# A change to a kernel

A Trainium2 kernel in raw Bass. Each change is traced through the code before it is run; then its result is given, and at the end why.

## The reference

~~~python
import numpy as np
import jax
import jax.numpy as jnp
def _softmax(x, axis=-1):
    return jax.nn.softmax(x, axis=axis)
def _gelu(x):
    return jax.nn.gelu(x, approximate=True)
def _silu(x):
    return jax.nn.silu(x)
def _sigmoid(x):
    return jax.nn.sigmoid(x)
def _layernorm(x, axis=-1, eps=1e-05):
    m = jnp.mean(x, axis=axis, keepdims=True)
    v = jnp.var(x, axis=axis, keepdims=True)
    return (x - m) / jnp.sqrt(v + eps)
def _scatter_add(tgt, idx, src, axis=0):
    return tgt.at[idx].add(src)
def _segment_sum(src, seg, n):
    return jax.ops.segment_sum(src, seg, n)
kernel_name = 'mk_seq_preln_d1_jaxref_r8_572a75'
def setup_inputs(seed: int=0):
    np.random.seed(seed)
    _w = jnp.asarray
    def _L0_attn_setup():
        import jax, jax.numpy as jnp
        import numpy as np
        D_MODEL = 128
        H = 8
        S = 128
        HD = 128
        LV = 12
        B = 2
        T = 256
        def _level_structure(t, num_levels):
            idx = np.arange(t)
            d = idx[:, None] - idx[None, :]
            lvl = np.where(d <= 0, 0, np.floor(np.log2(np.maximum(d, 1))).astype(np.int64) + 1)
            lvl = np.minimum(lvl, num_levels - 1)
            mask = d >= 0
            return (jnp.asarray(lvl), jnp.asarray(mask))
        key = jax.random.key(seed)
        ks = jax.random.split(key, 8)
        sd = 1.0 / np.sqrt(D_MODEL)
        return {'x': jax.random.normal(ks[0], (B, T, D_MODEL), jnp.float32), 'Wq': jax.random.normal(ks[1], (H * S, D_MODEL), jnp.float32) * sd, 'Wk': jax.random.normal(ks[2], (H * S, D_MODEL), jnp.float32) * sd, 'Wv': jax.random.normal(ks[3], (H * HD, D_MODEL), jnp.float32) * sd, 'Wg': jax.random.normal(ks[4], (H, D_MODEL), jnp.float32) * sd, 'bg': jnp.zeros((H,), jnp.float32), 'Wdl': jax.random.normal(ks[5], (H * LV, D_MODEL), jnp.float32) * sd, 'Lparam': jnp.ones((H, LV), jnp.float32), 'Wo': jax.random.normal(ks[6], (D_MODEL, H * HD), jnp.float32) / np.sqrt(H * HD), 'ln_g': jnp.ones((D_MODEL,), jnp.float32), 'ln_b': jnp.zeros((D_MODEL,), jnp.float32)}
    _L0_attn_in = _L0_attn_setup()
    def _L0_ffn_setup():
        import jax, jax.numpy as jnp
        import numpy as np
        IN_DIM = 128
        OUT_DIM = 128
        NUM_EXPERTS = 8
        TOP_K = 2
        key = jax.random.key(seed)
        ks = jax.random.split(key, 5)
        s = 1.0 / np.sqrt(IN_DIM)
        x = jax.random.normal(ks[0], (4, 256, IN_DIM), dtype=jnp.float32)
        Wg = jax.random.uniform(ks[1], (IN_DIM, NUM_EXPERTS), jnp.float32, -s, s)
        bg = jnp.zeros((NUM_EXPERTS,), jnp.float32)
        We = jax.random.uniform(ks[2], (NUM_EXPERTS, OUT_DIM, IN_DIM), jnp.float32, -s, s)
        be = jax.random.uniform(ks[3], (NUM_EXPERTS, OUT_DIM), jnp.float32, -s, s)
        return {'x': x, 'Wg': Wg, 'bg': bg, 'We': We, 'be': be}
    _L0_ffn_in = _L0_ffn_setup()
    _d = {'L0_attn_x': _L0_attn_in['x'], 'L0_attn_Wq': _L0_attn_in['Wq'], 'L0_attn_Wk': _L0_attn_in['Wk'], 'L0_attn_Wv': _L0_attn_in['Wv'], 'L0_attn_Wg': _L0_attn_in['Wg'], 'L0_attn_bg': _L0_attn_in['bg'], 'L0_attn_Wdl': _L0_attn_in['Wdl'], 'L0_attn_Lparam': _L0_attn_in['Lparam'], 'L0_attn_Wo': _L0_attn_in['Wo'], 'L0_attn_ln_g': _L0_attn_in['ln_g'], 'L0_attn_ln_b': _L0_attn_in['ln_b'], 'L0_ffn_Wg': _L0_ffn_in['Wg'], 'L0_ffn_bg': _L0_ffn_in['bg'], 'L0_ffn_We': _L0_ffn_in['We'], 'L0_ffn_be': _L0_ffn_in['be']}
    _x0 = _d['L0_attn_x']
    _d['L0_attn_x'] = jax.random.normal(jax.random.fold_in(jax.random.key(seed), 1), (8, 1024, 128), dtype=_x0.dtype)
    del _x0
    return _d
def reference(L0_attn_x, L0_attn_Wq, L0_attn_Wk, L0_attn_Wv, L0_attn_Wg, L0_attn_bg, L0_attn_Wdl, L0_attn_Lparam, L0_attn_Wo, L0_attn_ln_g, L0_attn_ln_b, L0_ffn_Wg, L0_ffn_bg, L0_ffn_We, L0_ffn_be):
    def _L0_attn_ref(x, Wq, Wk, Wv, Wg, bg, Wdl, Lparam, Wo, ln_g, ln_b):
        import jax, jax.numpy as jnp
        import numpy as np
        D_MODEL = 128
        H = 8
        S = 128
        HD = 128
        LV = 12
        B = 2
        T = 256
        def _level_structure(t, num_levels):
            idx = np.arange(t)
            d = idx[:, None] - idx[None, :]
            lvl = np.where(d <= 0, 0, np.floor(np.log2(np.maximum(d, 1))).astype(np.int64) + 1)
            lvl = np.minimum(lvl, num_levels - 1)
            mask = d >= 0
            return (jnp.asarray(lvl), jnp.asarray(mask))
        b, t, _ = x.shape
        q = (x @ Wq.T).reshape(b, t, H, S)
        k = (x @ Wk.T).reshape(b, t, H, S)
        v = (x @ Wv.T).reshape(b, t, H, HD)
        g = -jax.nn.softplus(x @ Wg.T + bg)
        dl = (x @ Wdl.T).reshape(b, t, H, LV)
        lam = jax.nn.softplus(dl + Lparam[None, None])
        G = jnp.cumsum(g, axis=1)
        lvl, mask = _level_structure(t, LV)
        scale = 1.0 / np.sqrt(S)
        scores = jnp.einsum('bthd,bshd->bhts', q, k) * scale
        Gh = G.transpose(0, 2, 1)
        logdecay = Gh[:, :, :, None] - Gh[:, :, None, :]
        logdecay = jnp.where(mask[None, None], logdecay, -jnp.inf)
        decay = jnp.exp(logdecay)
        lvl_oh = jax.nn.one_hot(lvl, LV, dtype=x.dtype)
        lamw = jnp.einsum('bthl,tsl->bhts', lam, lvl_oh)
        A = scores * decay * lamw
        y = jnp.einsum('bhts,bshd->bthd', A, v).reshape(b, t, H * HD)
        out = y @ Wo.T + x
        mu = out.mean(-1, keepdims=True)
        var = out.var(-1, keepdims=True)
        return (out - mu) * jax.lax.rsqrt(var + 1e-05) * ln_g + ln_b
    def _L0_ffn_ref(x, Wg, bg, We, be):
        import jax, jax.numpy as jnp
        import numpy as np
        IN_DIM = 128
        OUT_DIM = 128
        NUM_EXPERTS = 8
        TOP_K = 2
        gate = jax.nn.softmax(x @ Wg + bg, axis=-1)
        topk_vals, topk_idx = jax.lax.top_k(gate, TOP_K)
        onehot = jax.nn.one_hot(topk_idx, NUM_EXPERTS, dtype=gate.dtype)
        gate_sparse = jnp.einsum('bsk,bske->bse', topk_vals, onehot)
        gate_sparse = gate_sparse / jnp.sum(gate_sparse, axis=-1, keepdims=True)
        y = jnp.einsum('bsi,eoi->bseo', x, We) + be[None, None, :, :].transpose(0, 1, 2, 3)
        out = jnp.einsum('bseo,bse->bso', y, gate_sparse)
        return out
    x = L0_attn_x
    x = x + _L0_attn_ref(_layernorm(x, axis=-1), L0_attn_Wq, L0_attn_Wk, L0_attn_Wv, L0_attn_Wg, L0_attn_bg, L0_attn_Wdl, L0_attn_Lparam, L0_attn_Wo, L0_attn_ln_g, L0_attn_ln_b)
    x = x + _L0_ffn_ref(_layernorm(x, axis=-1), L0_ffn_Wg, L0_ffn_bg, L0_ffn_We, L0_ffn_be)
    return x
_drawn_inputs = setup_inputs
def setup_inputs(seed=0):
    import zlib
    import numpy as np
    out = dict(_drawn_inputs(seed))
    spreads = {'L0_attn_bg': (0.0, 0.345),
     'L0_attn_Lparam': (1.0, 0.2),
     'L0_attn_ln_g': (1.0, 0.2),
     'L0_attn_ln_b': (0.0, 0.1),
     'L0_ffn_bg': (0.0, 0.1)}
    factors = {'L0_ffn_be': 2.931}
    for name, (base, spread) in spreads.items():
        noise = np.random.default_rng([zlib.crc32(name.encode()), seed]).standard_normal(out[name].shape)
        drawn = base * np.exp(spread * noise) if base else spread * noise
        out[name] = jnp.asarray(drawn.astype(out[name].dtype))
    for name, factor in factors.items():
        out[name] = (out[name] * factor).astype(out[name].dtype)
    return out
~~~

## The kernel

This version passes the check below. Parts that the changes do not touch are left out, as marked.

~~~python
from contextlib import ExitStack
import numpy as np
import concourse.bass as bass
from concourse import mybir
P = 128
B, T, D = 8, 1024, 128
H = 8
LV = 12
E = 8
NC = T // P
NH = B * H
NLV = 11
LOW = 8
HIGH = NLV - LOW
TA = P // (2 * LOW)
NTA = P // TA
TB = 16
NTB = P // TB
KB = 2 * HIGH * TB
HF = P // 2
NLOG = LV * H + H
SCALE = 1.0 / np.sqrt(np.float32(P))
EPS = 1e-5
FLOOR = -60000.0
F32 = mybir.dt.float32
F32R = mybir.dt.float32r
F16 = mybir.dt.float16
BF16 = mybir.dt.bfloat16
# ... lines 29 to 35 stand in the diff
for _j in range(NC):
    for _lo in (0, T // 2):
        _a = max(_j * P, _lo)
        if _a < _lo + T // 2:
            GROUPS.append((_j, _a, _lo + T // 2))
NG = len(GROUPS)
UNITS = [[(0, 0, 8)], [(1, 1, 7)], [(2, 2, 6)], [(4, 4, 4), (5, 5, 3)], [(3, 3, 5)]]
NU = len(UNITS)
# ... lines 44 to 55 stand in the diff
    out = np.zeros((P, NCONST), np.float32)
    row = np.arange(P)
    s = np.arange(P)[None, None, :]
    def put(name, a):
        lo, hi = CONST[name]
        a = a.reshape(a.shape[0], -1)
        out[:a.shape[0], lo:hi] = a
    l_a, q_a = (row // 2 % LOW)[:, None, None], (row // (2 * LOW))[:, None, None]
    t_a = np.arange(NTA)[None, :, None] * TA + q_a
    put("ma0", (s <= t_a) & (level(t_a - s) == l_a))
    put("ma1", (s > t_a) & (level(P + t_a - s) == l_a))
    rb = np.arange(KB)
    l_b, q_b = (rb // 2 % HIGH + LOW)[:, None, None], (rb // (2 * HIGH))[:, None, None]
    t_b = np.arange(NTB)[None, :, None] * TB + q_b
    for d in (1, 2, 4):
# ... lines 71 to 77 stand in the diff
    out[:, CONST["first"][0]:CONST["first"][1]] = E - np.arange(E)
    return out
def program(nc, x, Wq, Wk, Wv, Wg, bg, Wdl, Lparam, Wo, ln_g, ln_b, fWg, fbg, fWe, fbe, masks, table, out):
    m_dram = nc.dram_tensor("m_scratch", [H, P, 2, P], F32, kind="Internal").ap()
    n_dram = nc.dram_tensor("n_scratch", [H // 2, P, 2, 2, P], F32, kind="Internal").ap()
    ea_dram = nc.dram_tensor("ea_scratch", [B, H * LOW, 2, T], F16, kind="Internal").ap()
    eb_dram = nc.dram_tensor("eb_scratch", [B, H * HIGH, 2, T], F16, kind="Internal").ap()
    with ExitStack() as outer:
        def sb(name, shape, dt=F32):
# ... lines 87 to 94 stand in the diff
        wet_lo = sb("wet_lo", [P, E * P], F32R)
        fwg2 = sb("fwg2", [P, 2 * E], F32R)
        wcat_hi = sb("wcat_hi", [P, NLOG], F32R)
        wcat_lo = sb("wcat_lo", [P, NLOG], F32R)
        def c(name, rows_=P):
            return cst[0:rows_, CONST[name][0] - NMASK:CONST[name][1] - NMASK]
# ... lines 101 to 107 stand in the diff
NA = LAG + 1
Q_U, NV = 2, 4
# ... lines 110 to 114 left out
HC = NC // 2
# ... lines 116 to 121 left out
U_AT = {0: 0, 3: 1, 5: 2, 7: 3, 10: 4}
Q_AT = {7: 0, 20: 1}
# ... lines 124 to 129 stand in the diff
           220: [('EL', 0)], 230: [('H', 2)], 233: [('H', 3)], 234: [('EL', 1)], 244: [('H', 4)], 257: [('H', 5)],
           264: [('H', 6)], 278: [('H', 7)], 286: [('H', 8)], 301: [('H', 9)], 316: [('H', 10)],
# ... lines 132 to 152 left out
LAST_TAKER = {"Y": (ACT_MORE, "y"), "T": (DVE_MORE, "t_low"), "Z": (DVE_MORE, "z"), "G": (DVE_MORE, "sums"),
              "EL": (DVE_MORE, "l_low"), "X": (DVE_MORE, "x_low"), "L": (DVE_MORE, "gate"), "H": (DVE_MORE, "up")}
def slot_pieces(n, place):
# ... lines 156 to 158 left out
    if place in Q_AT and 0 < n < NH - 1:
        out.append((("q", n + 1, Q_AT[place]), base + [k for k in Q_OUT if Q_OUT[k] == Q_AT[place]][0]))
    if n % 2 and place in V_AT and n + 1 < NH:
        out.append((("v", (n + 1) // 2, V_AT[place]), base + [k for k in V_LOW if V_LOW[k] == V_AT[place]][0]))
    for kind, i in PE_MORE.get(4 * NG * h + place, ()):
        table, name = LAST_TAKER[kind]
        at = 4 * NG * H * b + [k for k in table if (name, i) in table[k]][0]
        if kind in TOKEN_PIECES and b + 1 < B:
            out.append(((kind, b + 1, i), at))
        if kind not in TOKEN_PIECES and b:
            out.append(((kind, b - 1, i), at))
# ... lines 170 to 179 left out
_order += [p for _n in range(NH) for _g in range(4 * NG) for p in slot_pieces(_n, _g)]
_order += [(p, 4 * NH * NG + _i) for _i, p in enumerate(LAST_PIECES)]
for _p, _at in _order:
    _k = 0 if _until[0] < _until[1] else 1
    AUX_AT[_p] = (len(AUX_AT), _k, _count[_k])
# ... lines 185 to 191 stand in the diff
            return ctx.enter_context(nc.sbuf_tensor(name, shape, dt))
        def pb(name, shape):
            return ctx.enter_context(nc.psum_tensor(name, shape, F32))
        def sem(name):
            return ctx.enter_context(nc.semaphore(name))
# ... lines 197 to 200 left out
        ra = [sb(f"ra{k}", [P, NTA, TA, NC], F16) for k in range(2)]
# ... lines 202 to 233 left out
        gl = [sb(f"gl{k}", [P, NC, E]) for k in range(8)]
        gm = [sb(f"gm{k}", [P, NC]) for k in range(6)]
        yt = late[:, 0, :]
        def first_use(at, n, rows_=P):
            return w_all[0:rows_, at:at + n]
# ... lines 239 to 245 stand in the diff
        be_t, wsum, shift_e = (first_use(W1 + 2 * WD + i * E, E) for i in range(3))
        be8 = first_use(W1 + 2 * WD + 4 * E, P, E)
        we_v = we.rearrange("p (e c) -> p e c", e=E)
        wcr = first_use(W1 + 4 * WD, P, NLOG)
        row1 = first_use(W1 + 4 * WD + P, NLOG + 2 * P + E, 1)
# ... lines 251 to 263 left out
        mask_in, n_in = sem("mask_in"), sem("n_in")
        s_qk, s_vo, s_we, s_cst, s_ones = (sem(n) for n in ("s_qk", "s_vo", "s_we", "s_cst", "s_ones"))
        s_lw, s_row, s_exp = sem("s_lw"), sem("s_row"), sem("s_exp")
        s_consts, s_m, s_wot, s_wotc, s_n, s_wet = (sem(n) for n in ("s_consts", "s_m", "s_wot", "s_wotc", "s_n", "s_wet"))
# ... lines 268 to 274 stand in the diff
        aux_full, aux_free = sem("aux_full"), [sem(f"aux_free{k}") for k in range(2)]
        t = {k: sem(f"t_{k}") for k in ("x_in st mv ve rs sh xn0 xn1 hi abs exp ln lam g lamc sums run bias lnl ell el_hi "
                                        "el_lo stored").split()}
        e = {k: sem(f"e_{k}") for k in ("x_in xb st1 mv1 ve1 rs1 r0 r1 x1 st2 mv2 ve2 rs2 ms2 sh2 x20 x21 hi gate gexp gates "
                                        "chain total last h_full h_act h_chain side").split()}
        out_done = [sem(f"out_done{f}") for f in range(2)]
        RA_IN, RB_IN, EL = TA * 16, TB * 16, 4 * 16
        lng = rows[:, NLOG:NLOG + P]
        lnb = rows[:, NLOG + P:NLOG + 2 * P]
        fb = rows[:, NLOG + 2 * P:NLOG + 2 * P + E]
# ... lines 285 to 298 left out
        def tiles_of(part):
            return slice(0, NC) if part is None else halves[part]
        def upto(b, part):
            return 2 * b + (2 if part is None else part + 1)
        def parts(part):
            return 2 if part is None else 1
        def over(row, n, tiles):
            return row[:, None, :].broadcast_to([P, tiles, n])
        def over_experts(col):
            return col[:, :, None].broadcast_to([P, NC, E])
# ... lines 309 to 312 left out
        def store_el_part(eng, b, part):
            src = (elt_hi, elt_lo)[part]
            eng.dma_start(ea_dram[b, :, part], src[0:NA_ROWS, :]).then_inc(t["stored"], 16)
            eng.dma_start(eb_dram[b, :, part], src[NA_ROWS:NE_ROWS, :]).then_inc(t["stored"], 16)
# ... lines 317 to 331 left out
        def mean_var(dve, b, part, stats, mv, ve, s_st, s_mv, s_ve):
            tiles = tiles_of(part)
            base = b * MEAN_VAR + (MEAN_VAR if part else 0)
            even, odd = stats[:, tiles, 1], stats[:, tiles, 4]
            dve.wait_ge(s_st, NC * b + tiles.stop)
            dve.tensor_tensor(mv[:, 1, tiles], even, odd, ALU.add).then_inc(s_mv, 1)
            dve.tensor_tensor(mv[:, 2, tiles], even, odd, ALU.subtract).then_inc(s_mv, 1)
            dve.tensor_tensor(mv[:, 3, tiles], stats[:, tiles, 2], stats[:, tiles, 5], ALU.add).then_inc(s_mv, 1)
            dve.wait_ge(s_mv, base + 3)
            dve.tensor_scalar(mv[:, 0, tiles], mv[:, 1, tiles], -0.5, None, ALU.mult).then_inc(s_mv, 1)
            dve.scalar_tensor_tensor(mv[:, 4, tiles], mv[:, 2, tiles], 0.25, mv[:, 2, tiles], ALU.mult,
                                     ALU.mult).then_inc(s_mv, 1)
            dve.tensor_scalar(mv[:, 5, tiles], mv[:, 3, tiles], 1.0 / D, EPS, ALU.mult, ALU.add).then_inc(s_mv, 1)
            dve.wait_ge(s_mv, base + MEAN_VAR)
            dve.tensor_tensor(ve[:, tiles], mv[:, 4, tiles], mv[:, 5, tiles], ALU.add).then_inc(s_ve, parts(part))
        def pool_mean_var(pool, b, stats, mv, ve, s_st, s_mv, s_ve):
# ... lines 348 to 352 left out
            pool.tensor_scalar(mv[:, 0, :], mv[:, 1, :], -0.5, None, ALU.mult).then_inc(s_mv, 1)
            pool.tensor_scalar(mv[:, 5, :], mv[:, 3, :], 1.0 / D, EPS, ALU.mult, ALU.add).then_inc(s_mv, 1)
# ... lines 355 to 357 left out
            pool.tensor_tensor(mv[:, 4, :], mv[:, 2, :], mv[:, 2, :], ALU.mult).then_inc(s_mv, 1)
            pool.wait_ge(s_mv, base + MEAN_VAR)
            pool.tensor_tensor(ve[:, :], mv[:, 4, :], mv[:, 5, :], ALU.add).then_inc(s_ve, 2)
        def apply(eng, b, i0, dst, src, rs, sh, s_sh, s_dst):
            eng.wait_ge(s_sh, 2 * b + i0 // HC + 1)
            for i in range(i0, i0 + 2):
                eng.tensor_scalar(dst[:, i, :], src[:, i, :], rs[:, i:i + 1], sh[:, i:i + 1],
                                  ALU.mult, ALU.add).then_inc(s_dst, 1)
# ... lines 366 to 369 left out
        with nc.Block() as block:
            @block.sync
            def _(sp):
# ... lines 373 to 382 left out
                def load_levels(n):
                    if n >= 2:
                        sp.wait_ge(l_mm, NU * (n - 1))
                    sp.wait_ge(t["stored"], EL * (n // H + 1))
                    load_ra(sp, n, range(TA))
# ... lines 388 to 397 left out
                def load_m(n):
                    wait_full(sp, ("q", n - 2, 1))
                    sp.dma_start(mt[n % 2][:, :, :].bitcast(F32), m_dram[n % H]).then_inc(m_in[n % 2], 16)
                def load_n(p):
# ... lines 402 to 404 left out
                    for i in range(2):
                        sp.dma_start(nt[:, :, i, :].bitcast(F32),
                                     n_dram[p % (H // 2), :, :, 1 - i if swap else i, :]).then_inc(n_in, 16)
# ... lines 408 to 414 left out
                def store_weights(n):
                    if n == 0:
                        sp.dma_start(m_dram.rearrange("h c k n -> c h (k n)"),
                                     m_two[:, :, :, :].rearrange("c h k n -> c h (k n)")).then_inc(s_mst, 16)
                    else:
                        for part in range(2):
                            for i in range(2):
                                sp.dma_start(n_dram[:, :, part, i].rearrange("g c n -> c g n"),
# ... lines 423 to 429 stand in the diff
                sp.dma_start(per_head(wv), Wv.rearrange("(h e) c -> e h c", h=H)).then_inc(s_vo, 16)
                sp.dma_start(per_head(we), fWe.rearrange("e o c -> o e c")).then_inc(s_we, 16)
                sp.dma_start(mask[:, :], masks).then_inc(mask_in, 16)
# ... lines 433 to 445 left out
                sp.wait_ge(zeroed, 4)
                load_ra(sp, 0, range(TA // 2))
                load_rb(sp, 0, range(HALF_B, TB))
                load_ra(sp, 1, range(TA))
# ... lines 450 to 457 left out
                for n in range(NH):
# ... lines 459 to 486 left out
            def _(pool):
# ... lines 488 to 493 left out
                def deviation(b, part, ve, rs, s_ve, s_rs):
                    tiles = tiles_of(part)
                    pool.wait_ge(s_ve, upto(b, part))
                    pool.tensor_tensor(rs[:, tiles], ve[:, tiles], mhalf[:, tiles], ALU.pow).then_inc(s_rs, parts(part))
                    pool.wait_ge(s_rs, upto(b, part))
                def token_deviation(b):
                    deviation(b, None, t_ve, t_rs, t["ve"], t["rs"])
                    pool.tensor_tensor(t_sh[:, :], t_mv[:, 0, :], t_rs[:, :], ALU.mult).then_inc(t["sh"], 2)
                def first_deviation(b, part):
                    deviation(b, part, e_ve1, e_rs1, e["ve1"], e["rs1"])
                def second_deviation(b, part):
                    deviation(b, part, e_ve2, e_rs2, e["ve2"], e["rs2"])
                    tiles = tiles_of(part)
                    pool.tensor_tensor(e_sh2[:, tiles], e_mv2[:, 0, tiles], e_rs2[:, tiles], ALU.mult).then_inc(e["ms2"], parts(part))
                    pool.wait_ge(e["ms2"], upto(b, part))
                    pool.tensor_scalar(e_sh2[:, tiles], e_sh2[:, tiles], 1.0, None, ALU.add).then_inc(e["sh2"], parts(part))
                def first_apply(b, i0):
                    for i in range(i0, i0 + 2):
                        pool.tensor_scalar(yn[:, i, :], yn[:, i, :], e_mv1[:, 0, i:i + 1], e_rs1[:, i:i + 1],
                                           ALU.add, ALU.mult).then_inc(e["r0"], 1)
                def scale_y(b, f):
                    pool.wait_ge(e["r0"], NC * b + (f + 1) * HC)
                    pool.tensor_tensor(yn[:, halves[f], :], yn[:, halves[f], :], over(lng, P, HC), ALU.mult).then_inc(e["r1"], 1)
# ... lines 517 to 568 left out
                        if kind == "total" and b:
                            total(b - 1, i)
                pool.memset(ones, 1.0).then_inc(s_ones, 1)
                pool.memset(minus, -1.0).then_inc(s_ones, 1)
                pool.memset(mhalf[:, :], -0.5).then_inc(ready, 1)
                for k in range(2):
                    pool.memset(ra[k][:, :, :, :], 0.0).then_inc(zeroed, 1)
                    pool.memset(rb[k][:, :, :, :], 0.0).then_inc(zeroed, 1)
                pool.wait_ge(ready, 2)
                token_deviation(0)
                for i0 in range(HC, NC, 2):
                    token_apply(pool, 0, i0)
                for n in range(NH):
                    b, h = divmod(n, H)
                    for place in range(4 * NG):
                        if place % 4 == 1 and place // 4 in SPLIT:
                            low_a(n, place // 4)
                        if n == NH - 1 and place in LAST_XB:
# ... lines 587 to 596 left out
            def _(act):
                def exps(n, u):
                    k = n % 2
                    b, h = divmod(n, H)
                    act.wait_ge(l_mm, n * NU + u + 1)
# ... lines 602 to 604 left out
                    for d, i0, cnt in UNITS[u]:
                        l_tiles = l_region(n, u)[:, :, slot * HF:(slot + cnt) * HF].rearrange("p f (c i) -> p f c i", i=cnt)
                        slot += cnt
                        for i in range(i0, i0 + cnt):
                            for dd in (range(d, i + 1) if d == 5 else (d,)):
                                j = i - dd
                                last = act.activation(
                                    w[k][:, W_AT[j] + dd, :].rearrange("p (f c) -> p f c", f=2),
                                    l_tiles[:, :, :, i - i0], ACT.Exp,
                                    bias=bias[b % 2][:, h, BIAS_AT[dd] + j:BIAS_AT[dd] + j + 1])
                    last.then_inc(w_done, 1)
# ... lines 616 to 631 left out
                def token_high(b, f):
# ... lines 633 to 635 left out
                    act.activation(xt_hi[b % 2][:, f * HALF:(f + 1) * HALF], bank(("T", b, f)), ACT.Copy).then_inc(t["hi"], 1)
# ... lines 637 to 672 left out
                def high_x2(b, f):
                    wait_full(act, ("X", b, f))
                    act.activation(x2t_hi[:, f * HALF:(f + 1) * HALF], bank(("X", b, f)), ACT.Copy).then_inc(e["hi"], 1)
# ... lines 676 to 712 left out
                for at, n, src in ((0, LV * H, Lparam.rearrange("(a h) l -> a (h l)", a=1)),
# ... lines 714 to 716 left out
                                   (NLOG + 2 * P, E, fbg.rearrange("(a h) -> a h", a=1))):
                    act.dma_start(row1[0:1, at:at + n], src).then_inc(s_row, 16)
# ... lines 719 to 735 left out
                act.wait_ge(zeroed, 4)
                load_ra(act, 0, range(TA // 2, TA))
# ... lines 738 to 744 stand in the diff
                act.wait_ge(s_wetc, 2)
                for n in range(NH):
                    b, h = divmod(n, H)
                    for place in range(4 * NG):
# ... lines 749 to 751 left out
                        if place % 4 == 2 and g in U_AT and n + 1 < NH:
                            exps(n + 1, U_AT[g])
                        if n % 2 and place in V_HIGH and n + 1 < NH:
# ... lines 755 to 762 left out
                act.wait_ge(a_done, NH * NG)
# ... lines 764 to 770 left out
            def _(dve):
# ... lines 772 to 779 left out
                def low_v(p, u):
# ... lines 781 to 783 left out
                    dve.wait_ge(v_full_done, len(FULL) * p + sum(2 * k + 1 in FULL_KEYS for k in range(u + 1)))
# ... lines 785 to 798 left out
                def weigh(n, g):
                    j, t0, t1 = GROUPS[g]
                    at = W_AT[j] + t0 // P - j
                    if n == 0 and g == 0:
# ... lines 803 to 812 stand in the diff
                        dve.wait_ge(s_mst, 16)
                        dve.wait_ge(s_nst, 64)
# ... lines 815 to 826 left out
                def token_low(b, f):
                    piece = ("T", b, f)
                    cols = slice(f * HALF, (f + 1) * HALF)
                    dve.wait_ge(t["hi"], 2 * b + f + 1)
                    dve.tensor_tensor(xt_lo[b % 2][:, cols], bank(piece), xt_hi[b % 2][:, cols].bitcast(F32),
                                      ALU.subtract).then_inc(freed(piece), 1)
                def add_biases(b, f):
                    piece = ("Z", b, f)
                    wait_full(dve, piece)
                    dve.tensor_tensor(z[:, halves[f], :], bank(piece)[:, 0:HC * NLOG].rearrange("p (i n) -> p i n", i=HC),
                                      over(rows[:, 0:NLOG], NLOG, HC), ALU.add).then_inc(freed(piece), 1)
# ... lines 838 to 841 left out
                def guard(b):
                    dve.wait_ge(t["lam"], 2 * (b + 1))
                    dve.tensor_scalar(gd[:, :, :], z[:, :, LV * H:NLOG], -1.0, None, ALU.mult).then_inc(t["g"], 1)
                    dve.tensor_scalar(z[:, :, 0:NE_ROWS], z[:, :, 0:NE_ROWS], 1e-19, None, ALU.max).then_inc(t["lamc"], 1)
                by_head = sums[:, :, :, :].rearrange("p k i h -> p k h i")
                def take_sums(b):
# ... lines 848 to 853 left out
                    dve.tensor_scalar(bias[k][:, :, 0:NC], by_head[:, 0], -1.0, -FLOOR, ALU.mult, ALU.min).then_inc(t["bias"], 1)
# ... lines 855 to 875 left out
                def low_logs(b, f):
                    piece = ("EL", b, f)
                    for part, (r0, r1, q) in enumerate(EL_ROWS):
                        dve.wait_ge(t["el_hi"], b * 4 + f * 2 + part + 1)
                        dve.tensor_tensor(permuted(elt_lo, r0, r1, q, f),
                                          bank(piece)[r0:r1, :].rearrange("r (i t q) -> r q t i", q=q, i=HC),
                                          permuted(elt_hi, r0, r1, q, f),
                                          ALU.subtract).then_inc(freed(piece) if part else t["el_lo"], 1)
# ... lines 884 to 888 left out
                def last_sums(f):
                    b = B - 1
                    tiles = range(f * HC, (f + 1) * HC)
                    for i in tiles:
                        dve.scalar_tensor_tensor(yn[:, i, :], yn[:, i, :], e_mv1[:, 0, i:i + 1], lng, ALU.add,
                                                 ALU.mult).then_inc(e["r0"], 1)
# ... lines 895 to 930 left out
                def low_x2(b, f):
                    piece = ("X", b, f)
                    cols = slice(f * HALF, (f + 1) * HALF)
                    dve.wait_ge(e["hi"], 2 * b + f + 1)
                    dve.tensor_tensor(x2t_lo[:, cols], bank(piece), x2t_hi[:, cols].bitcast(F32),
                                      ALU.subtract).then_inc(freed(piece), 1)
                def gates(b, step):
# ... lines 938 to 965 left out
                    if step == 3:
# ... lines 967 to 970 left out
                        dve.tensor_tensor(gl[0][:, :, :], gl[1][:, :, :], over_experts(gm[0]), ALU.mult).then_inc(e["gates"], 1)
                        dve.wait_ge(e["gates"], b + 1)
                def add_up(b, hh):
# ... lines 974 to 980 left out
                    for acc, k, need in turns:
# ... lines 982 to 985 left out
                        if (f, k) == (0, 3):
                            ins = dve.tensor_scalar(acc[:, i, :], bank(piece)[:, k * P:(k + 1) * P], gl[0][:, i, ex:ex + 1],
                                                    None, ALU.mult)
                        else:
                            ins = dve.scalar_tensor_tensor(acc[:, i, :], bank(piece)[:, k * P:(k + 1) * P],
                                                           gl[0][:, i, ex:ex + 1], acc[:, i, :], ALU.mult, ALU.add)
                        ins.then_inc(freed(piece) if last else e["chain"], 1)
                def more(b, place):
                    for kind, i in DVE_MORE.get(place, ()):
# ... lines 995 to 1020 left out
                        if kind == "gate" and b:
                            gates(b - 1, i)
# ... lines 1023 to 1032 stand in the diff
                wait_full(dve, ("C", 0, 0))
                pc = bank(("C", 0, 0))
                dve.tensor_copy(wcr_t[:, 0:LV * H].rearrange("p (l h) -> p l h", h=H),
                                pc[:, 0:LV * H].rearrange("p (h l) -> p l h", h=H)).then_inc(s_cat, 1)
                dve.tensor_copy(be_t, pc[:, NLOG:NLOG + E]).then_inc(s_cat, 1)
# ... lines 1038 to 1045 left out
                dve.tensor_copy(rows[:, 0:LV * H].rearrange("p (l h) -> p l h", h=H),
                                pr[:, 0:LV * H].rearrange("p (h l) -> p l h", h=H)).then_inc(s_rows, 1)
                dve.tensor_copy(rows[:, LV * H:], pr[:, LV * H:NLOG + 2 * P + E]).then_inc(freed(("R", 0, 0)), 1)
# ... lines 1049 to 1056 left out
                dve.tensor_copy(fwg2[:, 0:E], fwg).then_inc(s_fwg, 1)
                dve.wait_ge(s_fwg, 1)
                dve.tensor_tensor(fwg2[:, E:], fwg, fwg2[:, 0:E].bitcast(F32), ALU.subtract).then_inc(s_fwg, 1)
                dve.wait_ge(s_m, 1)
                dve.tensor_scalar(m_two[:, :, 0, :].bitcast(F32R), per_head(pm[:, :]), float(SCALE), None, ALU.mult).then_inc(s_hi, 1)
# ... lines 1062 to 1065 left out
                dve.scalar_tensor_tensor(m_two[:, :, 1, :].bitcast(F32R), per_head(pm[:, :]), float(SCALE), m_two[:, :, 0, :], ALU.mult,
# ... lines 1067 to 1080 left out
                dve.scalar_tensor_tensor(shift_e, wsum, -1.0, be_t, ALU.mult, ALU.add).then_inc(s_wes, 1)
                dve.wait_ge(s_wes, 2)
                dve.scalar_tensor_tensor(we_v, shift_e[:, :, None].broadcast_to([P, E, P]), 1.0 / D, we_v, ALU.mult,
# ... lines 1084 to 1088 left out
                dve.wait_ge(s_wetc, 1)
                dve.tensor_tensor(wet_lo[:, :], pt, wet_hi[:, :].bitcast(F32), ALU.subtract).then_inc(s_wetc, 1)
                for u in range(2, NV):
# ... lines 1092 to 1102 stand in the diff
                            low_v((n + 1) // 2, V_LOW[place])
                        if n and n % 2 == 0 and place + 4 * NG in V_LOW:
                            low_v(n // 2, V_LOW[place + 4 * NG])
# ... lines 1106 to 1124 left out
                for step in range(4):
                    gates(B - 1, step)
# ... lines 1127 to 1130 left out
            def _(pe):
                def three(o, a_hi, a_lo, hi, lo):
                    pe.matmul(o, a_hi, hi, start=True, stop=False)
                    pe.matmul(o, a_hi, lo, start=False, stop=False)
                    return pe.matmul(o, a_lo, hi, start=False, stop=True)
                def unit(n, u):
# ... lines 1137 to 1141 left out
                    if n:
                        pe.wait_ge(w_done, n * NU + u)
                    elif u >= 2:
                        pe.wait_ge(w_done, u - 1)
# ... lines 1146 to 1150 left out
                    def mm(f, o, lhsT, rhs):
                        r = pe.matmul(o, lhsT, rhs, start=not started[f], stop=True, skip_group_check=True)
                        started[f] = True
                        return r
                    for d, i0, cnt in UNITS[u]:
                        l_bank = [l_region(n, u)[:, f, slot * HF:(slot + cnt) * HF].rearrange("p (c i) -> p c i", i=cnt)
                                  for f in range(2)]
                        if d <= 1:
                            for tb in range(NTA):
# ... lines 1160 to 1169 stand in the diff
                                last = mm(f, l_bank[f][:, at:at + TB, :], m(f"mb{d}", KB)[:, tb * P:(tb + 1) * P],
                                          rb[k][:, tb, :, i0:i0 + cnt])
                        if d in (3, 5):
                            for f in range(2):
                                last = mm(f, l_bank[f], m("m9" if d == 3 else "m10", KB),
# ... lines 1175 to 1177 left out
                    last.then_inc(l_mm, 1)
# ... lines 1179 to 1190 left out
                def residual(b, f):
                    if b:
                        pe.wait_ge(y_done, 2 * (b - 1) + f + 1)
                    else:
                        pe.wait_ge(w_done, NU)
                    o = o_ps[:, f * HALF:(f + 1) * HALF]
                    pe.matmul(o, identr[:, :], xt_lo[b % 2][:, f * HALF:(f + 1) * HALF], start=True, stop=True,
# ... lines 1198 to 1303 left out
                def last_experts(hh):
                    i, f = divmod(hh, 2)
                    if hh == 0:
                        pe.wait_ge(w_done, NH * NU)
# ... lines 1308 to 1338 left out
                def turn_level_weights():
                    o = claim(("C", 0, 0))
                    pe.transpose(o[:, 0:NLOG], wcr, c("ident")[0:NLOG, 0:NLOG])
                    pe.transpose(o[:, NLOG:NLOG + E], be8, c("ident")[0:E, 0:E]).then_inc(aux_full, 1)
                def spread_rows():
                    o = claim(("R", 0, 0))
                    fb_at = NLOG + 2 * P
                    pe.matmul(o[:, 0:fb_at + E], ones[0:1, :], row1, start=True, stop=True, skip_group_check=True)
                    pe.matmul(o[:, fb_at:fb_at + E], minus, fwg, start=False, stop=True,
# ... lines 1348 to 1354 left out
                def turn_out_weights():
                    pe.wait_ge(s_vo, 32)
                    for h in range(H):
                        cols = slice(h * P, (h + 1) * P)
                        last = pe.transpose(pt[:, cols], wo[:, cols], c("ident"))
# ... lines 1360 to 1367 left out
                def turn_expert_weights():
                    pe.wait_ge(s_wes, 3)
                    for k in range(E):
                        cols = slice(k * P, (k + 1) * P)
                        last = pe.transpose(pt[:, cols], we[:, cols], c("ident"))
                    last.then_inc(s_wet, 1)
# ... lines 1374 to 1380 stand in the diff
                pe.wait_ge(s_row, 16 * 6)
                spread_rows()
# ... lines 1383 to 1395 left out
                    query(0, u)
                pe.wait_ge(mask_in, 16)
# ... lines 1398 to 1404 stand in the diff
                        turn_expert_weights()
                    if u < 2:
# ... lines 1407 to 1414 left out
                for n in range(NH):
                    for place in range(4 * NG):
# ... lines 1417 to 1421 left out
                        if place % 4 == 2 and n + 1 < NH and g in U_AT:
                            unit(n + 1, U_AT[g])
                        for (kind, at, i), _ in slot_pieces(n, place):
                            piece(kind, at, i)
                for g in range(NG - LAG, NG):
                    values(NH - 1, g)
                    if g == NG - LAG:
                        turn_y(B - 1, 0)
                pe.wait_ge(a_done, NH * NG)
# ... lines 1431 to 1439 left out
def kernel(**inputs):
# ... lines 1441 to 1448 left out
    table = constants()
# ... lines 1450 to 1457 left out
~~~

## The check

Each version is built for the chip and then run in the instruction-level simulator with its race detector on. The run must end, and the outputs must be finite and agree with the reference within bounds. A version can fail by a data race, a semaphore race, a deadlock, NaN or inf, wrong values, a read of memory that it has not written, or a refusal by the build. The simulator fills memory that was never written with NaN and refuses most reads of bytes that still belong to an earlier tile.

## Change 1, to the kernel above

~~~diff
--- before.py
+++ after.py
@@ -29,7 +29,8 @@
 ALU = mybir.AluOpType
 ACT = mybir.ActivationFunctionType
 AX = mybir.AxisListType.X
-W_AT = [sum(NC - k for k in range(j)) for j in range(NC)]
+W_AT = [(NC + 1) * j if j < NC // 2 else (NC + 1) * (NC - 1 - j) + j + 1 for j in range(NC)]
+DIAGONAL = ((0, (NC - 1) * (NC // 2) + 1, NC + 1), (NC, NC * (NC // 2) + 1, NC))
 NT = sum(NC - j for j in range(NC))
 BIAS_AT = [sum(NC - k for k in range(d)) for d in range(NC)]
 GROUPS = []
@@ -44,12 +45,12 @@
 CONST = {}
 _at = 0
 for _name, _n in (("ma0", NTA * P), ("ma1", NTA * P), ("mb1", NTB * P), ("mb2", NTB * P), ("mb4", NTB * P),
-                  ("m9", P), ("m10", P), ("ident", P), ("tri", P), ("suf", P), ("first", E), ("neg", P)):
+                  ("m9", P), ("m10", P), ("ident", P), ("tri", P), ("suf", P), ("first", E)):
     CONST[_name] = (_at, _at + _n)
     _at += _n
 NCONST = _at
 NMASK = CONST["ident"][0]
-NCST = CONST["neg"][0]
+NCST = NCONST
 def constants():
     def level(d):
         return np.where(d <= 0, 0, np.floor(np.log2(np.maximum(d, 1))).astype(np.int64) + 1)
@@ -71,7 +72,6 @@
         put(f"mb{d}", level(d * P + t_b - s) == l_b)
     put("m9", np.broadcast_to(l_b[:, 0] == 9, (KB, P)))
     put("m10", np.broadcast_to(l_b[:, 0] == 10, (KB, P)))
-    put("neg", row[None, :] > row[:, None])
     put("ident", row[None, :] == row[:, None])
     put("tri", row[:, None] <= row[None, :])
     put("suf", row[:, None] > row[None, :])
@@ -87,8 +87,7 @@
             return outer.enter_context(nc.sbuf_tensor(name, shape, dt))
         cst = sb("cst", [P, NCST - NMASK])
         mask = sb("mask", [P, NMASK], F16)
-        negm = sb("negm", [P, P], BF16)
-        identb = sb("identb", [P, P, NC], BF16)
+        upper = sb("upper", [P, P])
         identr = sb("identr", [P, P], F32R)
         rows = sb("rows", [P, NLOG + 2 * P + E])
         wet_hi = sb("wet_hi", [P, E * P], F32R)
@@ -101,7 +100,7 @@
         def m(name, rows_=P):
             return mask[0:rows_, CONST[name][0]:CONST[name][1]]
         main_stage(nc, x, Wq, Wk, Wv, Wg, bg, Wdl, Lparam, Wo, ln_g, ln_b, fWg, fbg, fWe, fbe, masks, table, out,
-                   m_dram, n_dram, ea_dram, eb_dram, cst, mask, m, c, negm, identb, identr, rows,
+                   m_dram, n_dram, ea_dram, eb_dram, cst, mask, m, c, upper, identr, rows,
                    wet_hi, wet_lo, fwg2, wcat_hi, wcat_lo)
 MEAN_VAR = 6
 LAG = 5
@@ -124,6 +123,7 @@
 V_AT = {8: 0, 22: 1, 37: 2, 44: 3}
 Q_OUT = {10: 0, 23: 1}
 V_HIGH = {7: 0, 28: 1, 35: 2, 44: 3}
+D_AT = {18: 0, 34: 1}
 V_LOW = {15: 0, 32: 1, 41: 2, 52: 3}
 PE_MORE = {10: [('Y', 0)], 24: [('Y', 1)], 74: [('T', 0)], 88: [('Z', 0)], 104: [('T', 1)], 122: [('X', 0)],
            133: [('X', 1)], 137: [('Z', 1)], 141: [('L', 0)], 173: [('H', 0)], 200: [('G', 0)], 205: [('H', 1)],
@@ -185,7 +185,7 @@
     _count[_k] += 1
     _until[_k] = _at
 def main_stage(nc, x, Wq, Wk, Wv, Wg, bg, Wdl, Lparam, Wo, ln_g, ln_b, fWg, fbg, fWe, fbe, masks, table, out,
-               m_dram, n_dram, ea_dram, eb_dram, cst, mask, m, c, negm, identb, identr, rows,
+               m_dram, n_dram, ea_dram, eb_dram, cst, mask, m, c, upper, identr, rows,
                wet_hi, wet_lo, fwg2, wcat_hi, wcat_lo):
     with ExitStack() as ctx:
         def sb(name, shape, dt=F32):
@@ -239,7 +239,7 @@
         WD = H * P
         wq, wk, wo = (first_use(i * WD, WD) for i in range(3))
         wot = a_all[:, 0:WD]
-        ones, neg, minus = (first_use(at, P) for at in (4 * WD, 4 * WD + P, 3 * WD))
+        ones, minus = (first_use(at, P) for at in (4 * WD, 3 * WD))
         wcr_t, fwg = first_use(4 * WD + 2 * P, NLOG), first_use(4 * WD + 2 * P + NLOG, E)
         W1 = NT * P
         wv, we = (first_use(W1 + i * WD, WD) for i in range(2))
@@ -268,7 +268,7 @@
         s_hi, s_lo, s_mst, s_nst = (sem(n) for n in ("s_hi", "s_lo", "s_mst", "s_nst"))
         s_cat, s_rows, s_fwg, s_wes, s_wetc = (sem(n) for n in ("s_cat", "s_rows", "s_fwg", "s_wes", "s_wetc"))
         ra_in, rb_in, m_in = ([sem(f"{n}{k}") for k in range(2)] for n in ("ra_in", "rb_in", "m_in"))
-        l_mm, w_done, zeroed = sem("l_mm"), sem("w_done"), sem("zeroed")
+        l_mm, w_done, zeroed, masked = sem("l_mm"), sem("w_done"), sem("zeroed"), sem("masked")
         s_mm, a_done, a_hi_done, a_lo_done = sem("s_mm"), sem("a_done"), sem("a_hi_done"), sem("a_lo_done")
         q_hi_done, v_hi_done, v_full_done = sem("q_hi_done"), sem("v_hi_done"), sem("v_full_done")
         o_done, y_done, ready = sem("o_done"), sem("y_done"), sem("ready")
@@ -423,7 +423,6 @@
                                              n_two[:, i::2, part, :].bitcast(F32)).then_inc(s_nst, 16)
                 load_x(0)
                 sp.dma_start(cst[:, :], table[:, 0:NCST - NMASK]).then_inc(s_cst, 16)
-                sp.dma_start(neg, table[:, NCST - NMASK:]).then_inc(s_cst, 16)
                 sp.dma_start(per_head(wq), Wq.rearrange("(h e) c -> e h c", h=H)).then_inc(s_qk, 16)
                 sp.dma_start(per_head(wk), Wk.rearrange("(h e) c -> e h c", h=H)).then_inc(s_qk, 16)
                 sp.dma_start(wo, Wo).then_inc(s_vo, 16)
@@ -738,7 +737,7 @@
                 load_rb(act, 0, range(HALF_B))
                 act.wait_ge(s_cat, 4)
                 act.wait_ge(s_fwg, 2)
-                act.wait_ge(s_consts, 3)
+                act.wait_ge(s_consts, 2)
                 for u in range(NU):
                     exps(0, u)
                 act.wait_ge(s_rows, 1)
@@ -803,10 +802,17 @@
                         dve.wait_ge(s_n, 1)
                     if g == 0:
                         dve.wait_ge(w_done, (n + 1) * NU)
+                        dve.wait_ge(masked, 2 * (n + 1))
                     dve.wait_ge(s_mm, n * NG + g + 1)
                     dve.tensor_tensor(a[(n * NG + g) % NA][:, 0:t1 - t0], s_ps[:, g % 2, 0:t1 - t0],
                                       w[n % 2][:, at:at + (t1 - t0) // P, :].rearrange("p i n -> p (i n)"),
                                       ALU.mult).then_inc(a_done, 1)
+                def causal(n, part):
+                    lo, hi, step = DIAGONAL[part]
+                    tiles = w[n % 2][:, lo:hi:step, :]
+                    if part == 0:
+                        dve.wait_ge(w_done, n * NU + 1)
+                    dve.tensor_tensor(tiles, tiles, upper[:, None, :].broadcast_to([P, NC // 2, P]), ALU.min).then_inc(masked, 1)
                 def take_o(b, f):
                     dve.wait_ge(o_done, 2 * b + f + 1)
                     if b == 0 and f == 0:
@@ -1023,10 +1029,9 @@
                         if kind == "up" and b:
                             add_up(b - 1, i)
                 dve.memset(onesq[:, :], 1.0).then_inc(ready, 1)
-                dve.wait_ge(s_cst, 32)
-                dve.tensor_scalar(negm[:, :], neg, -1e30, None, ALU.mult).then_inc(s_consts, 1)
+                dve.wait_ge(s_cst, 16)
+                dve.tensor_scalar(upper[:, :], c("tri"), float(np.finfo(np.float32).max), None, ALU.mult).then_inc(s_consts, 1)
                 dve.tensor_copy(identr[:, :], c("ident")).then_inc(s_consts, 1)
-                dve.tensor_copy(identb[:, :, :], c("ident")[:, :, None].broadcast_to([P, P, NC])).then_inc(s_consts, 1)
                 for i0 in range(0, NC, 2):
                     token_statistics(0, i0)
                 token_mean(0)
@@ -1092,11 +1097,15 @@
                     first_v(u)
                 for u in range(Q_U):
                     take_q(1, u)
+                for part in range(2):
+                    causal(0, part)
                 for n in range(NH):
                     b, h = divmod(n, H)
                     for place in range(4 * NG):
                         if place % 4 == 1:
                             weigh(n, place // 4)
+                        if place in D_AT and n + 1 < NH:
+                            causal(n + 1, D_AT[place])
                         if place in Q_OUT and 0 < n < NH - 1:
                             take_q(n + 1, Q_OUT[place])
                         if n % 2 and place in V_LOW and n + 1 < NH:
@@ -1160,10 +1169,6 @@
                                 f, at = divmod(tb * TA, HF)
                                 last = mm(f, l_bank[f][:, at:at + TA, :], m(f"ma{d}")[:, tb * P:(tb + 1) * P],
                                           ra[k][:, tb, :, i0:i0 + cnt])
-                        if d == 0:
-                            for f in range(2):
-                                last = mm(f, l_bank[f], negm[:, :],
-                                          identb[:, f * HF:(f + 1) * HF, :])
                         if d in (1, 2, 4):
                             for tb in range(NTB):
                                 f, at = divmod(tb * TB, HF)
@@ -1374,7 +1379,7 @@
                 def keep_busy(o, count):
                     for _ in range(count):
                         pe.matmul(o, mask[:, 0:P], mask[:, 0:4 * P], start=True, stop=True, skip_group_check=True)
-                pe.wait_ge(s_cst, 32)
+                pe.wait_ge(s_cst, 16)
                 pe.wait_ge(s_lw, 48)
                 turn_level_weights()
                 pe.wait_ge(s_ones, 2)
@@ -1398,7 +1403,7 @@
                 keep_busy(s_ps[:, 1, :], 7)
                 for u in range(2):
                     value(0, u)
-                pe.wait_ge(s_consts, 3)
+                pe.wait_ge(s_consts, 2)
                 for u in range(NU):
                     unit(0, u)
                     if u == 0:
~~~

### Trace

1. The hunks in order:
   - `W_AT` is renumbered and `DIAGONAL` added: tile indices in `w`.
   - The `neg` constant leaves `CONST`; `NCST = NCONST`.
   - `negm` and `identb` leave SBUF; `upper` [P, P] fp32 enters, with its arguments.
   - `D_AT = {18: 0, 34: 1}`: DVE places.
   - `neg` leaves `first_use`; semaphore `masked` is added.
   - SP drops the `neg` DMA, so `s_cst` totals 16.
   - ACT and PE wait `s_consts` 2 instead of 3; DVE and PE wait `s_cst` 16.
   - `weigh` waits on `masked`; `causal` is new.
   - The DVE preamble writes `upper`, and `causal` is called twice before the loop and at `D_AT`.
   - PE loses the `negm`/`identb` matmuls of `d == 0`.

2. Do the new tile indices still partition 36 tiles?
   - For j<4, 9j gives 0, 9, 18, 27. For j = 4..7, 9(7-j)+j+1 gives 32, 24, 16, 8.
   - With 8-j tiles each: 0-7, 8, 9-15, 16-17, 18-23, 24-26, 27-31, 32-35. There is no overlap or gap.
   - `exps` writes `W_AT[j] + dd`. `weigh` reads `W_AT[j] + t0 // P - j` onward, so each j stays contiguous.
   - `DIAGONAL[0]` is (0, 29, 9): 0, 9, 18, 27. `DIAGONAL[1]` is (8, 33, 8): 8, 16, 24, 32. Each has four tiles, matching `NC // 2`, and together they hold all eight dd=0 tiles.

3. Does renumbering let an early `exps(0, u)` overwrite a first-use buffer in `w[0]`?
   - `wq`, `wk`, `wo` occupy tiles 0-23, `minus` 24, `ones` 32, `wcr_t` and `fwg` 34. `wv`, `we` and the rest start at tile 36, in `w[1]`.
   - Unit 0 now hits 0, 8, 9, 16, 18, 24, 27, 32. ACT waits `s_cat` 4 and `s_fwg` 2 before every unit, and `exps` waits `l_mm`.
   - PE reads `ones` and `minus` in `spread_rows`, before `unit(0, 0)`. The value path precedes it too. The Trainium skill's TensorE page says matmuls start and complete in program order, so `l_mm` covers those reads.
   - The dropped third `s_consts` count belonged to `identb`; the read of `neg`, in tile 33, is gone as well. The new numbering exposes nothing in the printed code.

4. Constants and counts.
   - One DMA remains on `s_cst`, giving 16; both printed waits ask for 16.
   - `s_consts` gets one increment from `upper` and one from `identr`, matching 2.
   - `NCST - NMASK` now covers `ident`, `tri`, `suf`, `first`. The host's slicing of `table` is left out.
   - SBUF loses 256 + 2048 bytes per partition and gains 512, so space falls.

5. Is the mask orientation right?
   - The old matmul gave `sum_k negm[k, m] * ident[k, n] = negm[n, m]`, nonzero where m > n: key above query.
   - `tri` is `row[:, None] <= row[None, :]`, so `upper` holds FLT_MAX at partition ≤ column and 0 elsewhere.
   - In `w` the partition is the key and the free index the query (`(f c)`). The minimum keeps s ≤ t and zeroes s > t, since exp is nonnegative.

6. Is the L bank still well formed without the last matmuls?
   - For d=0 the loop runs tb 0..15, with `divmod(tb * 8, 64)`: tb 0-7 fill bank f=0, tb 8-15 fill f=1.
   - Every column is written; the first `mm` of each f has start=True, later ones hit clear bits and overwrite. `last` is the tb=15 matmul, and `last.then_inc(l_mm, 1)` follows it.

7. Is `causal` ordered after the writer of its tiles?
   - Unit 0 is `(0, 0, 8)`, writing all eight diagonal tiles. It alone raises `w_done` to 5n+1, and part 0 waits `n * NU + 1`: 1 at n=0, 6 at n=1, 76 at n=15.
   - Part 1 has no wait, but follows on the same DVE queue behind that wait.
   - Other ACT units run meanwhile; they write dd ≥ 1 tiles, disjoint from the strided ones.
   - `upper` is read after ACT passed `s_consts` 2 and raised `w_done`, so its write reaches DVE through that chain. Closed without relying on DVE queue order.

8. Can `weigh` read unmasked data, or ACT overwrite `w` under `causal`?
   - `weigh(n, 0)` waits `masked` 2(n+1). Before the loop the count is headed to 2; at n=0 places 18 and 34 bring it to 4 for n=1. At n=14 it reaches 32, which n=15 needs; n=15 adds none. Every earlier increment is included in each exact wait.
   - ACT's reuse wait is left out. Any wait on `a_done` of a preceding use comes after `masked`, because all groups of that n follow `weigh(n, 0)`.

9. Could the new wait close a cycle?
   - At n, place 18, DVE has issued `weigh(n, 4)` and wants unit 0 of n+1. PE and ACT issue that unit at g=0, place 2.
   - `unit(n + 1, 0)` needs `w_done` (n+1)*5, already reached for `weigh(n, 0)`. Nothing it visibly needs comes from DVE after place 18.
   - Before the loop, `causal(0, 0)` waits for `w_done` 1. `unit(0, 0)` precedes the later PE units and its ACT inputs (`s_cat`, `s_fwg`, `s_consts`) are produced earlier on DVE. No cycle appears.

10. Operands: `tiles` is [P, 4, P] strided, `upper[:, None, :]` broadcasts to the same shape, and all lie in SBUF from partition 0. The input and output are the same pattern, so each element is read before its own write. Legal.

11. What does exp give above the diagonal now that -1e30 is not added?
   - `ma0` is zero for s > t, so L is 0 and the result is exp(bias).
   - The dd=0 bias is `min(-by_head, 60000)`, apparently the negated local cumulative g. With g near -0.8 per step, the tail of a chunk reaches about 100, past the 88.7 where fp32 exp overflows, so +inf can land in `w`.
   - `min(inf, 0)` is 0; there is no product 0*inf, and `weigh` reads only after `masked`. Kept entries have exponents G_t - G_s ≤ 0 plus log lambda, and stay finite.
   - The infinity is thus erased before any consumer. Whether a transient infinity in SBUF is itself refused is not shown; the stated check asks for finite outputs.

12. Forecast: the ordering, mask, indices and counts close. The riskiest new access is the in-place minimum on `w`, closed by `dve.wait_ge(w_done, n * NU + 1)` and `dve.wait_ge(masked, 2 * (n + 1))`. The remaining doubt is the transient infinity of step 11. A pass is expected.

Verdict before the run: it passes the check (chance of passing: 73 in 100).

### Result

The version produced NaN or inf.

~~~text
NonfiniteError: dt.float32@l_ps_set:[[1024, 128], [8, 128]]_acted has 2668 nonfinite elements, 16.2841796875%
~~~

## Trying a fix

Step 11 foresaw this infinity. In `l_ps_set`, 2668 of 128 × 128 results is 105 + … + 127: the masked entries of partitions 105 to 127. `ACT.Exp` overflows before `causal`. A repair must keep it finite: halve the diagonal exponent, mask, then square.

~~~diff
--- before.py
+++ after.py
@@ -611,5 +611,6 @@
                                     w[k][:, W_AT[j] + dd, :].rearrange("p (f c) -> p f c", f=2),
                                     l_tiles[:, :, :, i - i0], ACT.Exp,
-                                    bias=bias[b % 2][:, h, BIAS_AT[dd] + j:BIAS_AT[dd] + j + 1])
+                                    bias=bias[b % 2][:, h, BIAS_AT[dd] + j:BIAS_AT[dd] + j + 1],
+                                    scale=1.0 if dd else 0.5)
                     last.then_inc(w_done, 1)
                 def high_v(p, u):
@@ -803,5 +804,5 @@
                     if g == 0:
                         dve.wait_ge(w_done, (n + 1) * NU)
-                        dve.wait_ge(masked, 2 * (n + 1))
+                        dve.wait_ge(masked, 4 * (n + 1))
                     dve.wait_ge(s_mm, n * NG + g + 1)
                     dve.tensor_tensor(a[(n * NG + g) % NA][:, 0:t1 - t0], s_ps[:, g % 2, 0:t1 - t0],
@@ -814,4 +815,6 @@
                         dve.wait_ge(w_done, n * NU + 1)
                     dve.tensor_tensor(tiles, tiles, upper[:, None, :].broadcast_to([P, NC // 2, P]), ALU.min).then_inc(masked, 1)
+                    dve.wait_ge(masked, 4 * n + 2 * part + 1)
+                    dve.tensor_tensor(tiles, tiles, tiles, ALU.mult).then_inc(masked, 1)
                 def take_o(b, f):
                     dve.wait_ge(o_done, 2 * b + f + 1)
@@ -858,5 +861,5 @@
                                     bank(piece)[:, 0:3 * NC * H]).then_inc(freed(piece), 1)
                     wait_taken(dve, piece)
-                    dve.tensor_scalar(bias[k][:, :, 0:NC], by_head[:, 0], -1.0, -FLOOR, ALU.mult, ALU.min).then_inc(t["bias"], 1)
+                    dve.tensor_scalar(bias[k][:, :, 0:NC], by_head[:, 0], -0.5, -FLOOR, ALU.mult, ALU.min).then_inc(t["bias"], 1)
                     dve.tensor_scalar(run[:, :, :], sums[:, 0], FLOOR, None, ALU.max).then_inc(t["run"], 1)
                     dve.tensor_copy(bias[k][:, :, BIAS_AT[1]:BIAS_AT[1] + NC - 1],
~~~

The exponent crosses 88.7 near partition 105, so its maximum is roughly 108 in that tile; half stays finite, and other heads have room up to about 177. Masked entries become 0 before the square, kept ones regain their value. `masked` rises by 4 per n, with a wait between minimum and square. The main risk is a left-out reader of `bias[k][:, :, 0:NC]`, which would now see half; the later columns likely come from other sums. Chance of passing: 77 in 100.

The patched version passed the check.

The run confirms that halving the diagonal exponent, masking, then squaring passes; it was not run on a chip. No run separated the hunks. The patch cures the overflow for these inputs and keeps `causal`, but adds a DVE multiply and a wait per part. It bounds nothing: past about 177 the halved exp would overflow too, since the clamp stays at 60000. The forecast guessed that no left-out line reads the halved bias columns.

## Why change 1 failed

The check refuses a nonfinite result of the activation itself, whatever a later instruction makes of it. Before the change, `mm(f, l_bank[f], negm[:, :], ...)` added -1e30 where key exceeds query, so exp gave 0 there. The bias alone had no such bound: its clamp is `-FLOOR`.

On a chip (not run), `ALU.min` with 0 should erase a +Inf. The ScalarE page shows no fault raised for one, so this looks like the checker's objection only.

The trace in hindsight. Step 11 derived the overflow correctly, then discounted it: "The infinity is thus erased before any consumer." It left open whether a transient infinity is refused, yet weighed the change as if only values reaching an output count. The check's list of failures says "NaN or inf" without limiting it to outputs, so the step's remark that the check asks for finite outputs read it too narrowly.

Step 12 called the in-place minimum the riskiest access, noting that its ordering closes, and kept the infinity as the remaining doubt, but still expected a pass. The patched version keeps that minimum and changes what the exp feeds it.

Steps 2, 4 and 7 recount correctly. Step 8 is wrong that "n=15 adds none": `NH = B * H` is 64, so n=15 adds two more, and the last count, 128, is reached at n=62 for n=63; its conclusion about the waits still holds.

To carry over. When a causal mask moves from before an exp to after it, keep the exponent of the masked entries low enough that the exp's own result stays finite. A later minimum does not stop this check from refusing the infinity in the activation's result.
